# Reordering the conv layer's stacked projection from V, K, Q to Q, V, K, with its bias column loaded by separate DMAs

A Trainium2 kernel in raw Bass, reviewed for correctness before it was run.

## The reference

~~~python
import numpy as np
import jax
import jax.numpy as jnp
def _softmax(x, axis=-1):
    return jax.nn.softmax(x, axis=axis)
def _gelu(x):
    return jax.nn.gelu(x, approximate=True)
def _silu(x):
    return jax.nn.silu(x)
def _sigmoid(x):
    return jax.nn.sigmoid(x)
def _layernorm(x, axis=-1, eps=1e-05):
    m = jnp.mean(x, axis=axis, keepdims=True)
    v = jnp.var(x, axis=axis, keepdims=True)
    return (x - m) / jnp.sqrt(v + eps)
def _scatter_add(tgt, idx, src, axis=0):
    return tgt.at[idx].add(src)
def _segment_sum(src, seg, n):
    return jax.ops.segment_sum(src, seg, n)
kernel_name = 'mk_conv_attn_hybrid_d2_conv_nchw512_r2_37b21f'
def setup_inputs(seed: int=0):
    np.random.seed(seed)
    _w = jnp.asarray
    def _rec_inputs():
        import jax
        import jax.numpy as jnp
        _gk = jax.random.key(seed)
        x = -0.000125 + 0.9999 * jax.random.normal(jax.random.fold_in(_gk, 1), (16, 256, 32, 32), jnp.float32)
        return x
    x = _rec_inputs()
    def _L0_conv_setup():
        import jax, jax.numpy as jnp
        import numpy as np
        def conv1x1(x, W, b):
            return jnp.einsum('bchw,oc->bohw', x, W) + b[None, :, None, None]
        key = jax.random.key(seed)
        ks = jax.random.split(key, 10)
        B, C, H, W = (16, 256, 32, 32)
        c = C // 8
        s_in = 1.0 / np.sqrt(C)
        s_c = 1.0 / np.sqrt(c)
        return {'x': jax.random.normal(ks[0], (B, C, H, W), dtype=jnp.float32), 'Wq': jax.random.normal(ks[1], (c, C), dtype=jnp.float32) * s_in, 'bq': jax.random.normal(ks[2], (c,), dtype=jnp.float32) * 0.01, 'Wk': jax.random.normal(ks[3], (c, C), dtype=jnp.float32) * s_in, 'bk': jax.random.normal(ks[4], (c,), dtype=jnp.float32) * 0.01, 'Wv': jax.random.normal(ks[5], (c, C), dtype=jnp.float32) * s_in, 'bv': jax.random.normal(ks[6], (c,), dtype=jnp.float32) * 0.01, 'Wo': jax.random.normal(ks[7], (C, c), dtype=jnp.float32) * s_c, 'bo': jax.random.normal(ks[8], (C,), dtype=jnp.float32) * 0.01, 'gamma': jax.random.uniform(ks[9], (1,), dtype=jnp.float32)}
    _L0_conv_all = _L0_conv_setup()
    _L0_conv_in = {k: v for k, v in _L0_conv_all.items() if k in ('Wq', 'bq', 'Wk', 'bk', 'Wv', 'bv', 'Wo', 'bo', 'gamma')}
    del _L0_conv_all
    def _L1_attn_setup():
        import jax, jax.numpy as jnp
        import numpy as np
        B, S, D = (2, 1024, 256)
        H = 8
        G = 4
        LAMBDA_INIT = 0.2
        EPS = 1e-05
        key = jax.random.key(seed)
        ks = jax.random.split(key, 16)
        n = jax.random.normal
        return {'x': n(ks[0], (B, S, D), jnp.float32), 'K1_w': n(ks[1], (D, D), jnp.float32) * 0.02, 'K1_b': n(ks[2], (D,), jnp.float32) * 0.02, 'Q1_w': n(ks[3], (D, D), jnp.float32) * 0.02, 'K2_w': n(ks[4], (D, D), jnp.float32) * 0.02, 'K2_b': n(ks[5], (D,), jnp.float32) * 0.02, 'Q2_w': n(ks[6], (D, D), jnp.float32) * 0.02, 'V_w': n(ks[7], (D, D), jnp.float32) * 0.02, 'lambda_q1': n(ks[8], (H, 1), jnp.float32), 'lambda_k1': n(ks[9], (H, 1), jnp.float32), 'lambda_q2': n(ks[10], (H, 1), jnp.float32), 'lambda_k2': n(ks[11], (H, 1), jnp.float32), 'gn_w': jnp.ones((D,), jnp.float32), 'gn_b': jnp.zeros((D,), jnp.float32), 'out_w': n(ks[12], (D, D), jnp.float32) * 0.02, 'out_b': n(ks[13], (D,), jnp.float32) * 0.02}
    _L1_attn_all = _L1_attn_setup()
    _L1_attn_in = {k: v for k, v in _L1_attn_all.items() if k in ('K1_w', 'K1_b', 'Q1_w', 'K2_w', 'K2_b', 'Q2_w', 'V_w', 'lambda_q1', 'lambda_k1', 'lambda_q2', 'lambda_k2', 'gn_w', 'gn_b', 'out_w', 'out_b')}
    del _L1_attn_all
    def _L1_ffn_setup():
        import jax, jax.numpy as jnp
        import numpy as np
        B, T, D = (4, 512, 256)
        E, TOP_K, H = (8, 2, 128)
        key = jax.random.key(seed)
        ks = jax.random.split(key, 8)
        s = 0.02
        return {'x': jax.random.normal(ks[0], (B, T, D), dtype=jnp.float32), 'router': jax.random.normal(ks[1], (D, E), dtype=jnp.float32) * s, 'shared_gate': jax.random.normal(ks[2], (D, H), dtype=jnp.float32) * s, 'shared_up': jax.random.normal(ks[3], (D, H), dtype=jnp.float32) * s, 'shared_down': jax.random.normal(ks[4], (H, D), dtype=jnp.float32) * s, 'W_gate': jax.random.normal(ks[5], (E, D, H), dtype=jnp.float32) * s, 'W_up': jax.random.normal(ks[6], (E, D, H), dtype=jnp.float32) * s, 'W_down': jax.random.normal(ks[7], (E, H, D), dtype=jnp.float32) * s}
    _L1_ffn_all = _L1_ffn_setup()
    _L1_ffn_in = {k: v for k, v in _L1_ffn_all.items() if k in ('router', 'shared_gate', 'shared_up', 'shared_down', 'W_gate', 'W_up', 'W_down')}
    del _L1_ffn_all
    return {'x': x, 'L0_conv_Wq': _L0_conv_in['Wq'], 'L0_conv_bq': _L0_conv_in['bq'], 'L0_conv_Wk': _L0_conv_in['Wk'], 'L0_conv_bk': _L0_conv_in['bk'], 'L0_conv_Wv': _L0_conv_in['Wv'], 'L0_conv_bv': _L0_conv_in['bv'], 'L0_conv_Wo': _L0_conv_in['Wo'], 'L0_conv_bo': _L0_conv_in['bo'], 'L0_conv_gamma': _L0_conv_in['gamma'], 'L1_attn_K1_w': _L1_attn_in['K1_w'], 'L1_attn_K1_b': _L1_attn_in['K1_b'], 'L1_attn_Q1_w': _L1_attn_in['Q1_w'], 'L1_attn_K2_w': _L1_attn_in['K2_w'], 'L1_attn_K2_b': _L1_attn_in['K2_b'], 'L1_attn_Q2_w': _L1_attn_in['Q2_w'], 'L1_attn_V_w': _L1_attn_in['V_w'], 'L1_attn_lambda_q1': _L1_attn_in['lambda_q1'], 'L1_attn_lambda_k1': _L1_attn_in['lambda_k1'], 'L1_attn_lambda_q2': _L1_attn_in['lambda_q2'], 'L1_attn_lambda_k2': _L1_attn_in['lambda_k2'], 'L1_attn_gn_w': _L1_attn_in['gn_w'], 'L1_attn_gn_b': _L1_attn_in['gn_b'], 'L1_attn_out_w': _L1_attn_in['out_w'], 'L1_attn_out_b': _L1_attn_in['out_b'], 'L1_ffn_router': _L1_ffn_in['router'], 'L1_ffn_shared_gate': _L1_ffn_in['shared_gate'], 'L1_ffn_shared_up': _L1_ffn_in['shared_up'], 'L1_ffn_shared_down': _L1_ffn_in['shared_down'], 'L1_ffn_W_gate': _L1_ffn_in['W_gate'], 'L1_ffn_W_up': _L1_ffn_in['W_up'], 'L1_ffn_W_down': _L1_ffn_in['W_down']}
def reference(x, L0_conv_Wq, L0_conv_bq, L0_conv_Wk, L0_conv_bk, L0_conv_Wv, L0_conv_bv, L0_conv_Wo, L0_conv_bo, L0_conv_gamma, L1_attn_K1_w, L1_attn_K1_b, L1_attn_Q1_w, L1_attn_K2_w, L1_attn_K2_b, L1_attn_Q2_w, L1_attn_V_w, L1_attn_lambda_q1, L1_attn_lambda_k1, L1_attn_lambda_q2, L1_attn_lambda_k2, L1_attn_gn_w, L1_attn_gn_b, L1_attn_out_w, L1_attn_out_b, L1_ffn_router, L1_ffn_shared_gate, L1_ffn_shared_up, L1_ffn_shared_down, L1_ffn_W_gate, L1_ffn_W_up, L1_ffn_W_down):
    import jax
    import jax.numpy as jnp
    def _L0_conv_ref(x, Wq, bq, Wk, bk, Wv, bv, Wo, bo, gamma):
        import jax, jax.numpy as jnp
        import numpy as np
        def conv1x1(x, W, b):
            return jnp.einsum('bchw,oc->bohw', x, W) + b[None, :, None, None]
        B, C, H, W = x.shape
        c = Wq.shape[0]
        N = H * W
        queries = conv1x1(x, Wq, bq).reshape(B, c, N)
        keys = conv1x1(x, Wk, bk).reshape(B, N, c)
        attn = jax.nn.softmax(jnp.einsum('bcn,bnd->bcd', queries, keys), axis=-1)
        values = conv1x1(x, Wv, bv).reshape(B, c, N)
        out = jnp.einsum('bcd,bdn->bcn', attn, values).reshape(B, c, H, W)
        out = conv1x1(out, Wo, bo)
        return out * gamma + x
    def _L1_attn_ref(x, K1_w, K1_b, Q1_w, K2_w, K2_b, Q2_w, V_w, lambda_q1, lambda_k1, lambda_q2, lambda_k2, gn_w, gn_b, out_w, out_b):
        import jax, jax.numpy as jnp
        import numpy as np
        B, S, D = (2, 1024, 256)
        H = 8
        G = 4
        LAMBDA_INIT = 0.2
        EPS = 1e-05
        b, s, d = x.shape
        hd = d // H
        def heads(t):
            return t.reshape(b, s, H, hd).transpose(0, 2, 1, 3)
        q1 = heads(x @ Q1_w.T)
        k1 = heads(x @ K1_w.T + K1_b)
        q2 = heads(x @ Q2_w.T)
        k2 = heads(x @ K2_w.T + K2_b)
        v = heads(x @ V_w.T)
        scale = hd ** 0.5
        a1 = jax.nn.softmax(jnp.einsum('bhqd,bhkd->bhqk', q1, k1) / scale, axis=-1)
        a2 = jax.nn.softmax(jnp.einsum('bhqd,bhkd->bhqk', q2, k2) / scale, axis=-1)
        lam = jnp.exp(lambda_q1 * lambda_k1) - jnp.exp(lambda_q2 * lambda_k2) + LAMBDA_INIT
        attn = a1 - lam.reshape(1, H, 1, 1) * a2
        o = jnp.einsum('bhqk,bhkd->bhqd', attn, v)
        o = o.transpose(0, 2, 1, 3).reshape(b, s, d)
        xc = o.transpose(0, 2, 1).reshape(b, G, d // G, s)
        mu = xc.mean(axis=(2, 3), keepdims=True)
        var = xc.var(axis=(2, 3), keepdims=True)
        xn = ((xc - mu) * jax.lax.rsqrt(var + EPS)).reshape(b, d, s)
        xn = xn * gn_w[None, :, None] + gn_b[None, :, None]
        y = xn.transpose(0, 2, 1) @ out_w.T + out_b
        return y
    def _L1_ffn_ref(x, router, shared_gate, shared_up, shared_down, W_gate, W_up, W_down):
        import jax, jax.numpy as jnp
        import numpy as np
        B, T, D = (4, 512, 256)
        E, TOP_K, H = (8, 2, 128)
        b, t, d = x.shape
        n = b * t
        x_flat = x.reshape(n, d)
        shared_out = jax.nn.silu(x_flat @ shared_gate) * (x_flat @ shared_up) @ shared_down
        probs = jax.nn.softmax(x_flat @ router, axis=-1)
        topk_scores, topk_idx = jax.lax.top_k(probs, TOP_K)
        combine = jnp.zeros((n, E), dtype=x.dtype)
        combine = combine.at[jnp.arange(n)[:, None], topk_idx].set(topk_scores)
        gate = jax.nn.silu(jnp.einsum('nd,edh->enh', x_flat, W_gate))
        up = jnp.einsum('nd,edh->enh', x_flat, W_up)
        y = jnp.einsum('enh,ehd->end', gate * up, W_down)
        routed_out = jnp.einsum('ne,end->nd', combine, y)
        return (shared_out + routed_out).reshape(b, t, d)
    def _gn(v, G=32, eps=1e-05):
        B_, C_, H_, W_ = v.shape
        g = v.reshape(B_, G, C_ // G, H_, W_)
        m = jnp.mean(g, axis=(2, 3, 4), keepdims=True)
        s = jnp.var(g, axis=(2, 3, 4), keepdims=True)
        return ((g - m) / jnp.sqrt(s + eps)).reshape(v.shape)
    def _ln_c(v, eps=1e-06):
        m = jnp.mean(v, axis=1, keepdims=True)
        s = jnp.var(v, axis=1, keepdims=True)
        return (v - m) / jnp.sqrt(s + eps)
    def _ln_t(v, eps=1e-05):
        m = jnp.mean(v, axis=-1, keepdims=True)
        s = jnp.var(v, axis=-1, keepdims=True)
        return (v - m) / jnp.sqrt(s + eps)
    def _to_tokens(v):
        B_, C_, H_, W_ = v.shape
        return v.reshape(B_, C_, H_ * W_).transpose(0, 2, 1)
    def _from_tokens(t, like):
        B_, C_, H_, W_ = like.shape
        return t.transpose(0, 2, 1).reshape(B_, C_, H_, W_)
    x = _L0_conv_ref(x, L0_conv_Wq, L0_conv_bq, L0_conv_Wk, L0_conv_bk, L0_conv_Wv, L0_conv_bv, L0_conv_Wo, L0_conv_bo, L0_conv_gamma)
    t = _to_tokens(x)
    t = t + _L1_attn_ref(_ln_t(t), L1_attn_K1_w, L1_attn_K1_b, L1_attn_Q1_w, L1_attn_K2_w, L1_attn_K2_b, L1_attn_Q2_w, L1_attn_V_w, L1_attn_lambda_q1, L1_attn_lambda_k1, L1_attn_lambda_q2, L1_attn_lambda_k2, L1_attn_gn_w, L1_attn_gn_b, L1_attn_out_w, L1_attn_out_b)
    t = t + _L1_ffn_ref(_ln_t(t), L1_ffn_router, L1_ffn_shared_gate, L1_ffn_shared_up, L1_ffn_shared_down, L1_ffn_W_gate, L1_ffn_W_up, L1_ffn_W_down)
    x = _from_tokens(t, x)
    return x
_drawn_inputs = setup_inputs
def setup_inputs(seed=0):
    import zlib
    import numpy as np
    out = dict(_drawn_inputs(seed))
    spreads = {'L1_attn_gn_w': (1.0, 0.2), 'L1_attn_gn_b': (0.0, 0.318)}
    factors = {'L0_conv_bq': 2.896,
     'L0_conv_bk': 8.0,
     'L1_attn_K1_b': 8.0,
     'L1_attn_K2_b': 8.0,
     'L1_attn_out_b': 3.146,
     'L1_ffn_router': 8.0,
     'L1_ffn_shared_gate': 5.525,
     'L1_ffn_shared_up': 5.416,
     'L1_ffn_shared_down': 5.456,
     'L1_ffn_W_gate': 8.0,
     'L1_ffn_W_up': 8.0,
     'L1_ffn_W_down': 8.0}
    for name, (base, spread) in spreads.items():
        noise = np.random.default_rng([zlib.crc32(name.encode()), seed]).standard_normal(out[name].shape)
        drawn = base * np.exp(spread * noise) if base else spread * noise
        out[name] = jnp.asarray(drawn.astype(out[name].dtype))
    for name, factor in factors.items():
        out[name] = (out[name] * factor).astype(out[name].dtype)
    return out
~~~

## The kernel before

This version passed the check below.

Parts that the change does not touch are left out, as marked.

~~~python
from contextlib import ExitStack
import numpy as np
import concourse.bass as bass
from concourse import mybir
F32 = mybir.dt.float32
F32R = mybir.dt.float32r
ACT = mybir.ActivationFunctionType
ALU = mybir.AluOpType
AX = mybir.AxisListType
P = 128
B, C, N = 16, 256, 1024
CT = C // P
NT = N // P
HALF = 512
NH = N // HALF
CR = 32
NR = N // P
HEADS, HD = 8, 32
UNITS = 2 * HEADS
SCALE = float(HD) ** -0.5
E, HID = 8, 128
NE = E + 1
CQ = 256
AUX = 96
KS = AUX + 2
NST, NP, NS = 3, 4, 2
PAIRS = NT // 2
SUM_GROUPS = ((0, 1, 2), (3, 4, 5), (6, 7))
ALONE = ()
GROUPS = len(SUM_GROUPS)
ADDED_KT = tuple(kt for group in SUM_GROUPS for kt in group[1:])
LN_EPS = 1e-5
W_QK = 0
W_V = W_QK + 4 * CT * C
W_O = W_V + CT * C
W_R = W_O + CT * C
W_GU = W_R + CT * E
W_DOWN = W_GU + NE * 2 * CT * HID
W_SEL = W_DOWN + NE * C
W_SPLIT = W_SEL + E
F_QKV = 0
F_WO = F_QKV + CT * 3 * CR
F_ID = F_WO + C
F_BLK = F_ID + P
F_IDX = F_BLK + P
F_VEC = F_IDX + NT * E
(V_BVK, V_BO, V_GAM, V_K1B, V_K2B, V_GNW, V_GNB, V_OUTB, V_LAM) = (
    0, 1, 3, 4, 6, 8, 10, 12, 14)
F_ALL = F_VEC + V_LAM + 32
def adds(tile):
    u, kt = divmod(tile, NT)
    upto = max([kt] + [group[1] for group in SUM_GROUPS if kt == group[0]])
    return len(ADDED_KT) * u + sum(at <= upto for at in ADDED_KT)
def ones_after(u, pair):
    late = {2: (u, 0), 0: (u - 1, 1), 1: (u - 1, 2)}.get(pair)
    return [late] if late and late[0] >= 0 else []
AHEAD = NT + 4
PROJ_BESIDE = ((5, 1), (5, 2), (5, 3), (6, 0))
def back_bank(i, k):
    return (0, 1, 4, 5)[k] if i else (k + 2) % 4
def ring_order():
    before = [("proj", t) for t in range(4)] + [("score", 0, q) for q in range(NT)] + [("turn", 0)]
    before += [("score", *divmod(n, NT)) for n in range(NT, AHEAD)]
    beside = {}
    for u in range(UNITS):
        for pair in range(PAIRS):
            beside[u, pair] = [("turn", u + 1)] if 2 * pair == 2 * NT - AHEAD and u + 1 < UNITS else []
# ... lines 68 to 74 left out
BEFORE, BESIDE = ring_order()
RING = BEFORE + [item for place in sorted(BESIDE) for item in BESIDE[place]]
RING_AT = {item: n for n, item in enumerate(RING)}
SLOT_USES = [len(range(s, UNITS, NST)) for s in range(NST)]
STACK_DMAS, AUX_DMAS = 5, 2
DVE_STEPS = 144
RECIP_AT, HEAD_AT = (4, 5), 6
RECIPS = len(RECIP_AT)
FIRST_STEPS = 14
def build(nc, x, w_split, w_full, out):
    ctx = ExitStack()
    with ctx:
        def sb(name, shape, dt=F32):
            return ctx.enter_context(nc.sbuf_tensor(name, shape, dt))
        def sem(name):
            return ctx.enter_context(nc.semaphore(name))
# ... lines 91 to 94 left out
        gbo = sb("gamma_bo", [P, CT])
        nlam = sb("minus_lambda", [P, HEADS])
        xin = sb("x_tile", [P, CT, N])
        res = sb("residual", [P, CT, N])
        xh = sb("act_hi", [P, CT, N], F32R)
        xl = sb("act_lo", [P, CT, N], F32R)
        stage = sb("stage", [P, 2, 4, N])
        stack = sb("stack", [P, NST, 2, N], F32R)
        probs = sb("probs", [P, NP, N])
        psums = sb("prob_sums", [P, NS, N])
        vt = sb("v_tokens", [P, NT, C])
        ocm = xin
        oh = sb("o_head", [P, 2, CQ])
        rec = sb("recip_sum", [P, CQ])
        comb_t = stack[:, NST - 1, 0, :]
        nm = sb("minus_max", [P, 2, NT])
        mrow = sb("max_rows", [NT, 2, P], F32R)
        small = sb("small", [P, 160])
        route = sb("route", [P, 6, NT * E])
        ot = route[:, 0:4, :].rearrange("p a n -> p (a n)")
        flat = stage[:, :, :, :].rearrange("p a t n -> p (a t n)")
        xt = flat[:, 0:NT * C].rearrange("p (t c) -> p t c", t=NT)
        vkq_sb = flat[0:3 * CR, 4096:4096 + N]
        vk_sb = vkq_sb[0:2 * CR, :]
        qt_sb = flat[:, 5120:5120 + NR * CR].rearrange("p (r c) -> p r c", r=NR)
        kt_sb = flat[:, 5376:5376 + NR * CR].rearrange("p (r c) -> p r c", r=NR)
        a2_sb = flat[0:CR, 5632:5632 + C]
        at_sb = flat[0:CR, 5888:5888 + 5 * CR].rearrange("p (a c) -> p a c", a=5)
        on_sb = flat[:, 0:CT * N].rearrange("p (t n) -> p t n", t=CT)
        raw_rest = probs[:, :, :].rearrange("p s n -> p (s n)")[:, 0:W_SPLIT - W_DOWN]
        th = flat[:, 0:2 * HALF].rearrange("p (s n) -> p s n", s=2)
        hid = flat[:, 1024:1024 + 2 * HALF].rearrange("p (s n) -> p s n", s=2)
        hh, hl = (stack[:, slot, 0, :].rearrange("p (s n) -> p s n", s=2) for slot in range(2))
        gu = flat[:, 2048:2048 + HALF]
        guu = flat[:, 2560:2560 + HALF]
        lrow = flat[:, 3072:3072 + N]
        last_out = flat[:, 3072:3072 + CT * HALF].rearrange("p (t n) -> p t n", t=CT)
        ps = ctx.enter_context(nc.psum_tensor("psum", [P, 8, HALF], F32))
        def wide(slot):
            return ps[:, 2 - 2 * slot:4 - 2 * slot, :]
        def ident():
            return wf[:, F_ID:F_ID + P]
        def vec(c, n=1, rows=P):
            return wf[0:rows, F_VEC + c:F_VEC + c + n]
        def conv_small(c):
# ... lines 140 to 155 left out
        proj_hi = sem("proj_hi")
        stack_in = [sem(f"stack_in{s}") for s in range(NST)]
        aux_in = [sem(f"aux_in{s}") for s in range(NST)]
        st_full, p_ready, pv_done = sem("st_filled"), sem("probs_ready"), sem("pv_done")
        sum_pool, ones_done = sem("sum_by_pool"), sem("ones_done")
        o_free, oh_ready = sem("o_free"), sem("o_head_ready")
        o_in = [sem(f"o_in{s}") for s in range(2)]
        g_stat, g_full, g_var, g_sd, g_coef = sem("gn_stat"), sem("gn_filled"), sem("gn_var"), sem("gn_sd"), sem("gn_coefficients")
        on_ready, on_hi, on_lo = sem("on_ready"), sem("on_hi"), sem("on_lo")
        y1_full, y1_ready = sem("y1_filled"), sem("y1_ready")
        r_full, r_rows, r_z, r_exp, r_comb = sem("router_filled"), sem("router_rows"), sem("router_z"), sem("router_exp"), sem("combine_ready")
        cb_full, cb_hi, cb_lo = sem("combine_filled"), sem("combine_hi"), sem("combine_lo")
        f_full, f_th, f_hid, f_hi, f_lo, f_down, f_out = (
            sem("ffn_filled"), sem("ffn_tanh"), sem("ffn_hidden"), sem("ffn_hidden_hi"), sem("ffn_hidden_lo"), sem("ffn_down"), sem("ffn_out"))
        block = ctx.enter_context(nc.Block())
        @block.sync
        def _(sp):
            sp.dma_start(wf[:, :], w_full).then_inc(full_in, 16)
            sp.dma_start(flat[:, 0:W_DOWN], w_split[:, 0:W_DOWN]).then_inc(raw_in, 16)
            sp.dma_start(raw_rest, w_split[:, W_DOWN:W_SPLIT]).then_inc(raw_in, 16)
            sp.dma_start(xin[:, :, :], x[0].rearrange("(t p) n -> p t n", p=P)).then_inc(x_in, 16)
            def load_keys(n):
                sp.wait_ge(vk_ready, n * NH + NH)
                sp.dma_start(kt_sb.rearrange("p r c -> p (r c)"), vk_sb[CR:2 * CR, :]
                             .rearrange("p (a n) -> p a n", a=4)).then_inc(kt_in, 16)
            load_keys(0)
            def batch(b, following):
                def load_stack(u):
                    s, rows, m = u % NST, slice(HD * (u // 2 % 4), HD * (u // 2 % 4) + HD), u % 2
                    st = stack[:, s, :, :].bitcast(F32)
                    q_parts = ((st[HD:2 * HD, 0, :], stage[rows, 1, 2 * m, :]),
                               (st[2 * HD:3 * HD, 0, :], stage[rows, 0, 2 * m, :]))
                    k_parts = ((st[0:HD, :, :], stage[rows, 0, 2 * m:2 * m + 2, :]),
                               (st[HD:2 * HD, 1, :], stage[rows, 0, 2 * m + 1, :]),
                               (st[2 * HD:3 * HD, 1, :], stage[rows, 1, 2 * m + 1, :]))
                    for t, parts in ((2 * m, q_parts), (2 * m + 1, k_parts)):
                        if u < 2:
                            sp.wait_ge(ring_free, b * len(RING) + RING_AT["proj", t] + 1)
                        elif u >= NST and t == 2 * m:
                            sp.wait_ge(st_full, b * 2 * UNITS * NT + (u - NST + 1) * 2 * NT)
                        for dst, src in parts:
                            sp.dma_start(dst, src).then_inc(stack_in[s], 16)
                def load_aux(u):
                    sp.wait_ge(ring_free, b * len(RING) + RING_AT["turn", u] + 1)
                    for part in range(2):
                        sp.dma_start(stack[AUX + part:AUX + part + 1, u % NST, 0, :].bitcast(F32)
                                     .rearrange("p (t n) -> p t n", t=NT),
                                     mrow[:, part, :].bitcast(F32)).then_inc(aux_in[u % NST], 16)
                def save_head(h):
                    sp.wait_ge(oh_ready, b * HEADS + h + 1)
                    for c in range(4):
                        sp.dma_start(ocm[HD * (h % 4):HD * (h % 4) + HD, h // 4, c * CQ:(c + 1) * CQ],
# ... lines 208 to 218 left out
                save_head(HEADS - 1)
                sp.wait_ge(on_lo, b * NH * CT + NH * CT)
                sp.dma_start(xin[:, :, :], x[following].rearrange("(t p) n -> p t n", p=P)).then_inc(x_in, 16)
                load_keys(b + 1)
                for half in range(NH):
                    sp.wait_ge(f_out, b * NH * CT + CT + CT * (half + 1))
                    cols = slice(half * HALF, (half + 1) * HALF)
                    sp.dma_start(out[b].rearrange("(t p) n -> p t n", p=P)[:, :, cols],
# ... lines 227 to 229 left out
            batch(B - 1, B - 1)
            sp.wait_ge(y_out[0], B * 16)
            sp.wait_ge(y_out[1], (B + 1) * 16)
        @block.gpsimd
        def _(pool):
# ... lines 235 to 245 left out
                        total = psums[:, n % NS, :]
                        for kt in group[1:]:
                            k = u * NT + kt
                            pool.wait_ge(p_ready, b * 2 * UNITS * NT + 2 * k + 2)
                            if kt == group[1] and n >= NS:
                                pool.wait_ge(ones_done, b * UNITS * GROUPS + n - NS + 1)
                            if kt > group[1]:
                                pool.wait_ge(sum_pool, b * UNITS * len(ADDED_KT) + adds(k) - 1)
                            first = probs[:, (k - 1) % NP, :] if kt == group[1] else total
                            nc.gpsimd.tensor_tensor(total, first, probs[:, k % NP, :], ALU.add).then_inc(sum_pool, 1)
                        if g == 0 and u % 2 and u >= 3:
                            add_head((u - 3) // 2)
                add_head(HEADS - 1)
        @block.scalar
        def _(act):
            act.wait_ge(raw_in, 32)
            nc.scalar.activation(wh[:, 0:W_DOWN], flat[:, 0:W_DOWN], ACT.Copy).then_inc(setup, 1)
            nc.scalar.activation(wh[:, W_DOWN:W_SPLIT], raw_rest, ACT.Copy).then_inc(setup, 1)
            act.wait_ge(full_in, 16)
            act.wait_ge(setup_step, 2)
            nc.scalar.activation(small[:, 16:32], small[:, 0:16], ACT.Exp).then_inc(setup_step, 1)
            def conv_vk(n, half):
                act.wait_ge(vk_full, n * NH + half + 1)
                nc.scalar.activation(vkq_sb[:, half * HALF:(half + 1) * HALF], ps[0:3 * CR, 2 + half, :],
                                     ACT.Identity, bias=vec(V_BVK, rows=3 * CR)).then_inc(vk_ready, 1)
            def conv_exp(n):
                act.wait_ge(a_max, n + 1)
                nc.scalar.activation(at_sb[:, 0, :], ps[0:CR, 7, C:C + CR], ACT.Exp, bias=conv_small(0),
                                     accum_out=conv_small(1)).then_inc(a_exp, 1)
            act.wait_ge(setup, 6)
            conv_vk(0, 0)
            conv_vk(0, 1)
            conv_exp(0)
            def normalise(n, i):
                act.wait_ge(t_var, n * 2 + i + 1)
                nc.scalar.activation(small[:, 64:72], small[:, 56:64], ACT.Sqrt).then_inc(t_sd, 1)
                act.wait_ge(t_rs, n * 2 + i + 1)
                for k in range(2):
                    for tt in (2 * k, 2 * k + 1):
                        last = nc.scalar.activation(
                            xt[:, tt, :], ps[:, 6 + k, (tt % 2) * C:(tt % 2 + 1) * C], ACT.Identity,
                            bias=small[:, 80 + tt:81 + tt], scale=small[:, 72 + tt:73 + tt])
                    last.then_inc(n_act, 1)
            normalise(0, 0)
            with act.Fori(0, B) as b:
                def layer_norm(i):
                    for k in range(4):
                        act.wait_ge(back_full, b * 8 + 4 * i + k + 1)
                        cols = slice((k // 2) * HALF, (k // 2 + 1) * HALF)
                        nc.scalar.activation(xh[:, k % 2, cols], ps[:, back_bank(i, k), :], ACT.Copy).then_inc(back_hi, 1)
                layer_norm(0)
                def project(n):
                    g, t = divmod(n, 4)
                    act.wait_ge(ring_full, b * len(RING) + RING_AT["proj", n] + 1)
                    dst = stage[:, 0, t, :].bitcast(F32R)
                    src = wide(RING_AT["proj", n] % 2).rearrange("p h n -> p (h n)")
# ... lines 302 to 306 left out
                    ins.then_inc(proj_hi, 1)
                act.wait_ge(y_out[1], b * 16 + 16)
                for t in range(4):
                    project(t)
                for k in range(4):
                    act.wait_ge(v_full, b * 4 + k + 1)
                    nc.scalar.activation(vt[:, 2 * k:2 * k + 2, :],
                                         ps[:, 4 + k, :].rearrange("p (t c) -> p t c", t=2),
                                         ACT.Copy).then_inc(v_ready, 1)
                for u in range(UNITS):
                    for kt in range(NT):
                        k = u * NT + kt
                        if k >= NP:
                            act.wait_ge(pv_done, b * UNITS * NT + k - NP + 1)
                            if k == NP or adds(k - NP) > adds(k - NP - 1):
                                act.wait_ge(sum_pool, b * UNITS * len(ADDED_KT) + adds(k - NP))
                        for half in range(2):
                            act.wait_ge(st_full, b * 2 * UNITS * NT + 2 * k + half + 1)
                            nc.scalar.activation(probs[:, k % NP, half * HALF:(half + 1) * HALF],
                                                 ps[:, 4 + half, :], ACT.Exp).then_inc(p_ready, 1)
                        for item in BESIDE[u, kt // 2] if kt % 2 == 0 else []:
                            if item[0] == "proj":
                                if item[1] == 4:
                                    for s in range(NST):
                                        done = len(range(s, 8, NST))
                                        act.wait_ge(stack_in[s], (b * SLOT_USES[s] + done) * STACK_DMAS * 16)
                                project(item[1])
                act.wait_ge(g_var, b + 1)
                nc.scalar.activation(small[:, 104:106], small[:, 102:104], ACT.Sqrt).then_inc(g_sd, 1)
                act.wait_ge(g_coef, b + 1)
                for s in range(2):
                    act.wait_ge(o_in[s], (b + 1) * (HEADS // 2) * 4 * 16)
                for half in range(NH):
                    cols = slice(half * HALF, (half + 1) * HALF)
                    for t in range(CT):
                        nc.scalar.activation(xh[:, t, cols], ocm[:, t, cols], ACT.Identity, scale=small[:, 106 + t:107 + t],
                                             bias=small[:, 108 + t:109 + t]).then_inc(on_hi, 1)
                normalise(b, 1)
                layer_norm(1)
                for half in range(NH):
                    conv_vk(b + 1, half)
                act.wait_ge(r_z, b + 1)
                nc.scalar.activation(route[:, 1, :], route[:, 0, :], ACT.Exp).then_inc(r_exp, 1)
                def hidden_hi(i):
                    act.wait_ge(f_hid, b * NH * NE + i + 1)
                    if i >= 2:
                        act.wait_ge(f_down, b * NH * NE + i - 1)
                    nc.scalar.activation(hh[:, i % 2, :], hid[:, i % 2, :], ACT.Copy).then_inc(f_hi, 1)
                for i in range(NH * NE):
                    if i == 3:
                        nc.scalar.activation(last_out, res[:, :, HALF:N], ACT.Copy).then_inc(res_saved, 1)
                    if i == 1:
                        act.wait_ge(cb_full, b + 1)
                        nc.scalar.activation(comb_t[0:E, :], ps[0:E, 0:2, :].rearrange("p h n -> p (h n)"),
                                             ACT.Copy).then_inc(cb_hi, 1)
                    if i == NE + 1:
                        conv_exp(b + 1)
                    act.wait_ge(f_full, b * NH * NE + i + 1)
                    if i >= 2:
                        act.wait_ge(f_hid, b * NH * NE + i - 1)
                    nc.scalar.activation(th[:, i % 2, :], ps[:, 2 + 3 * (i % 2), :], ACT.Tanh,
                                         scale=0.5).then_inc(f_th, 1)
# ... lines 369 to 373 left out
        def _(dve):
            v = nc.vector
            dve.wait_ge(full_in, 16)
            lam = wf[:, F_VEC + V_LAM:F_VEC + V_LAM + 32].rearrange("p (m a h) -> p m a h", m=2, a=2)
            for m in range(2):
                v.tensor_tensor(small[:, 8 * m:8 * m + 8], lam[:, m, 0, :], lam[:, m, 1, :],
                                ALU.mult).then_inc(setup_step, 1)
            v.tensor_scalar(gbo[:, :], vec(V_BO, 2), vec(V_GAM), None, ALU.mult).then_inc(setup, 1)
            dve.wait_ge(setup_step, 3)
            v.tensor_tensor(small[:, 40:48], small[:, 24:32], small[:, 16:24], ALU.subtract).then_inc(setup_step, 1)
            dve.wait_ge(setup_step, 4)
            v.tensor_scalar(nlam[:, :], small[:, 40:48], -0.2, None, ALU.add).then_inc(setup, 1)
            dve.wait_ge(setup, 4)
            v.tensor_tensor(wl[:, 0:W_DOWN], flat[:, 0:W_DOWN], wh[:, 0:W_DOWN], ALU.subtract).then_inc(setup, 1)
            v.tensor_tensor(wl[:, W_DOWN:W_SEL], raw_rest[:, 0:W_SEL - W_DOWN], wh[:, W_DOWN:W_SEL],
                            ALU.subtract).then_inc(setup, 1)
            dve.wait_ge(setup, 6)
            v.memset(small[:, 1:2], 0.0).then_inc(f_out, CT)
            v.memset(small[:, 0:1], 0.0).then_inc(y_out[1], 16)
            def conv_q(n):
                dve.wait_ge(q_full, n + 1)
                v.tensor_copy(qt_sb, ps[:, 7, 0:NR * CR].rearrange("p (r c) -> p r c", r=NR)).then_inc(q_ready, 1)
            def conv_max(n):
                dve.wait_ge(a_full, n + 1)
                v.tensor_reduce(conv_small(0), ps[0:CR, 7, C:C + CR], AX.X, ALU.max, negate=True).then_inc(a_max, 1)
            def conv_probs(n):
                dve.wait_ge(a_exp, n + 1)
                v.reciprocal(conv_small(2), conv_small(1)).then_inc(a_rec, 1)
                dve.wait_ge(a_rec, n + 1)
                v.tensor_scalar(at_sb[:, 1:5, :], at_sb[:, 0:1, :].broadcast_to([CR, 4, CR]), conv_small(2),
                                None, ALU.mult).then_inc(a_ready, 1)
            def conv_wo(n):
                dve.wait_ge(a2_full, n + 1)
                v.tensor_scalar(a2_sb, ps[0:CR, 7, 0:C], vec(V_GAM, rows=CR), None, ALU.mult).then_inc(a2_ready, 1)
            def residual(n, half):
                cols = slice(half * HALF, (half + 1) * HALF)
                for t in range(CT):
                    k = CT * half + t
                    dve.wait_ge(c_full, n * 4 + 1 + k)
                    v.scalar_tensor_tensor(res[:, t, cols], ps[:, 2 + k, :], gbo[:, t:t + 1], xin[:, t, cols],
                                           ALU.add, ALU.add).then_inc(x_used, 1)
            conv_q(0)
            conv_max(0)
            conv_probs(0)
            conv_wo(0)
            for half in range(NH):
                residual(0, half)
            taken = [0]
            def link_from(base, ins):
                taken[0] += 1
                ins.then_inc(step, 1)
                dve.wait_ge(step, base + taken[0])
# ... lines 426 to 443 left out
            def normalise(n, i, base):
                dve.wait_ge(t_sd, n * 2 + i + 1)
                link_from(base, v.reciprocal(small[:, 72:80], small[:, 64:72]))
                v.scalar_tensor_tensor(small[:, 80:88], small[:, 40:48], -0.5, small[:, 72:80],
                                       ALU.mult, ALU.mult).then_inc(t_rs, 1)
                dve.wait_ge(t_rs, n * 2 + i + 1)
                for k in range(2, 4):
# ... lines 451 to 458 left out
            with dve.Fori(0, B) as b:
# ... lines 460 to 470 left out
                def ring_step(item):
# ... lines 472 to 482 left out
                    elif item[0] == "score":
                        _, u, q = item
                        v.tensor_reduce(nm[:, u % 2, q:q + 1], flat_in, AX.X, ALU.max,
                                        negate=True).then_inc(ring_free, 1)
                    else:
                        u = item[1]
# ... lines 489 to 503 left out
                def head_out(u):
                    h, bank = u // 2, 6 + u % 2
                    dve.wait_ge(step, base + taken[0])
                    if u % 2 == 0:
                        if h >= 2:
                            dve.wait_ge(o_in[h % 2], (b * (HEADS // 2) + h // 2) * 4 * 16)
                        v.tensor_tensor(oh[:, h % 2, :], ps[:, bank, 0:CQ], rec[:, :], ALU.mult).then_inc(o_free, 1)
                    else:
                        if h:
                            dve.wait_ge(oh_ready, b * HEADS + h)
                        v.scalar_tensor_tensor(ot[:, :], ps[:, bank, 0:CQ], nlam[:, h:h + 1], rec[:, :],
                                               ALU.mult, ALU.mult).then_inc(o_free, 1)
                def head_statistics(h):
                    dve.wait_ge(oh_ready, b * HEADS + h + 1)
# ... lines 518 to 550 left out
                for side in range(2):
                    rows = slice(64 * side, 64 * side + 64)
                    v.tensor_copy(small[rows, 96:100], groups[rows, :, side]).then_inc(step, 1)
                    taken[0] += 1
                dve.wait_ge(step, base + taken[0])
                link(v.tensor_tensor(small[:, 100:102], small[:, 96:98], small[:, 96:98], ALU.mult))
                link(v.tensor_tensor(small[:, 100:102], small[:, 98:100], small[:, 100:102], ALU.subtract))
                v.tensor_scalar(small[:, 102:104], small[:, 100:102], LN_EPS, None, ALU.add).then_inc(g_var, 1)
                dve.wait_ge(g_sd, b + 1)
                link(v.reciprocal(small[:, 106:108], small[:, 104:106]))
                link(v.tensor_tensor(small[:, 106:108], small[:, 106:108], vec(V_GNW, 2), ALU.mult))
                link(v.tensor_tensor(small[:, 108:110], small[:, 96:98], small[:, 106:108], ALU.mult))
                v.tensor_tensor(small[:, 108:110], vec(V_GNB, 2), small[:, 108:110], ALU.subtract).then_inc(g_coef, 1)
                dve.wait_ge(g_coef, b + 1)
                for s in range(2):
                    dve.wait_ge(o_in[s], (b + 1) * (HEADS // 2) * 4 * 16)
                for half in range(NH):
                    cols = slice(half * HALF, (half + 1) * HALF)
                    for t in range(CT):
                        v.tensor_scalar(on_sb[:, t, cols], ocm[:, t, cols], small[:, 106 + t:107 + t],
                                        small[:, 108 + t:109 + t], ALU.mult, ALU.add).then_inc(on_ready, 1)
                    for t in range(CT):
                        dve.wait_ge(on_ready, b * NH * CT + half * CT + t + 1)
# ... lines 574 to 609 left out
                link(v.tensor_tensor(r3(2), r3(2), r3(3), ALU.add))
                v.tensor_tensor(r3(5), r3(2), r3(0), ALU.mult).then_inc(r_comb, 1)
                def hidden_lo(i):
                    dve.wait_ge(f_hi, b * NH * NE + i + 1)
# ... lines 614 to 620 left out
                for i in range(NH * NE):
# ... lines 622 to 640 left out
                    if e == 0:
                        v.scalar_tensor_tensor(hid[:, i % 2, :], gu, 0.5, ps[:, bank + 1, :],
                                               ALU.mult, ALU.mult).then_inc(f_hid, 1)
                    else:
                        link(v.tensor_tensor(guu, gu, ps[:, bank + 1, :], ALU.mult))
                        v.tensor_tensor(hid[:, i % 2, :], guu, ps[:, bank + 2, :], ALU.mult).then_inc(f_hid, 1)
                    if i:
                        hidden_lo(i - 1)
# ... lines 649 to 657 left out
                sum_out(1)
                assert taken[0] == DVE_STEPS, taken[0]
        @block.tensor
        def _(pe):
            mm = nc.tensor.matmul
            def split_mm(dst, w, wn, act_cols, first=True, last=True):
                n, ins = 0, None
                for kt in range(CT):
                    for wt, xx in ((wh, xh), (wl, xh), (wh, xl)):
                        ins = mm(dst, wt[:, w + kt * wn[0]:w + kt * wn[0] + wn[1]], xx[:, kt, act_cols],
                                 start=(first and n == 0), stop=(last and n == 3 * CT - 1))
                        n += 1
                return ins
            pe.wait_ge(full_in, 16)
            pe.wait_ge(setup, 6)
            pe.wait_ge(filled, 2)
            wqvk = wf[:, F_QKV:F_QKV + CT * 3 * CR].rearrange("p (t w) -> p t w", t=CT)
            def conv_q(n):
                rows = slice(2 * CR, 3 * CR)
                qr = vkq_sb[rows, :].rearrange("p (m r) -> p r m", r=NR)
                for r in range(NR):
                    last = nc.tensor.transpose(ps[:, 7, r * CR:(r + 1) * CR], qr[:, r, :],
                                               wf[rows, F_ID + 2 * CR:F_ID + 3 * CR])
                last.then_inc(q_full, 1)
            def conv_vk(n, half):
                if half == 0:
                    pe.wait_ge(x_in, n * 16 + 16)
                for kt in range(CT):
                    last = mm(ps[0:3 * CR, 2 + half, :], wqvk[:, kt, :],
                              xin[:, kt, half * HALF:(half + 1) * HALF], start=(kt == 0), stop=(kt == CT - 1))
                last.then_inc(vk_full, 1)
            def conv_scores(n):
                pe.wait_ge(q_ready, n + 1)
                pe.wait_ge(kt_in, n * 16 + 16)
                for r in range(NR):
                    last = mm(ps[0:CR, 7, C:C + CR], qt_sb[:, r, :], kt_sb[:, r, :], start=(r == 0), stop=(r == NR - 1))
                last.then_inc(a_full, 1)
            def conv_wo(n):
                pe.wait_ge(a_ready, n + 1)
                mm(ps[:, 7, 0:C], at_sb[:, 1:5, :].rearrange("p a c -> p (a c)"), wf[0:CR, F_WO:F_WO + C],
                   start=True, stop=True).then_inc(a2_full, 1)
            def conv_last(k):
                mm(ps[:, 2 + k, :], a2_sb[:, (k % 2) * P:(k % 2 + 1) * P],
                   vk_sb[0:CR, (k // 2) * HALF:(k // 2 + 1) * HALF], start=True, stop=True).then_inc(c_full, 1)
            for half in range(NH):
                conv_vk(0, half)
            pe.wait_ge(vk_ready, NH)
            conv_q(0)
            conv_scores(0)
            conv_wo(0)
            pe.wait_ge(a2_ready, 1)
            for k in range(4):
                conv_last(k)
            def tokens(n, i):
                for tt in range(NT):
                    if tt % 4 == 0:
                        pe.wait_ge((x_used, y1_ready)[i], n * 4 + tt // 2 + 2)
                    for ct in range(CT):
                        last = nc.tensor.transpose(ps[:, 4 + (tt // 2 + 2) % 4, (tt % 2) * C + ct * P:(tt % 2) * C + ct * P + P],
                                                   res[:, ct, tt * P:(tt + 1) * P], ident())
                    if tt % 2:
                        last.then_inc(t_full, 1)
            tokens(0, 0)
            with pe.Fori(0, B) as b:
# ... lines 722 to 797 left out
                for u in range(UNITS):
                    s = u % NST
                    pe.wait_ge(aux_in[s], (b * SLOT_USES[s] + u // NST + 1) * AUX_DMAS * 16)
                    for pair in range(PAIRS):
                        for kt in (2 * pair, 2 * pair + 1):
                            k = u * NT + kt
                            for half in range(NH):
                                if k >= 1:
                                    pe.wait_ge(p_ready, b * 2 * UNITS * NT + 2 * k + half - 1)
                                mm(ps[:, 4 + half, :], stack[0:KS, s, 1, kt * P:(kt + 1) * P],
                                   stack[0:KS, s, 0, half * HALF:(half + 1) * HALF], start=True,
                                   stop=True).then_inc(st_full, 1)
                            if kt % 2 == 0:
                                for item in BESIDE[u, pair]:
# ... lines 812 to 820 left out
                pe.wait_ge(g_stat, b + 1)
                mm(ps[:, 0, 0:8], wf[:, F_BLK:F_BLK + P], small[:, 88:96], start=True, stop=True).then_inc(g_full, 1)
                for k in range(4):
                    half = k // 2
                    pe.wait_ge(on_lo, b * NH * CT + CT * half + CT)
                    split_mm(ps[:, k, :], W_O + (k % 2) * P, (C, P),
                             slice(half * HALF, (half + 1) * HALF)).then_inc(y1_full, 1)
                layer_norm(1)
                for half in range(NH):
# ... lines 830 to 849 left out
                for i in range(NH * NE):
                    half, e = divmod(i, NE)
                    cols = slice(half * HALF, (half + 1) * HALF)
                    if i == 0:
                        pe.wait_ge(vk_ready, b * NH + 2 * NH)
                    if i == NE + 1:
                        conv_scores(b + 1)
# ... lines 857 to 870 left out
                    if i == NE + 2:
                        pe.wait_ge(a2_ready, b + 2)
                    if e:
                        last = mm(ps[:, bank + 2, :], wh[:, W_SEL + e - 1:W_SEL + e].broadcast_to([P, P]), comb_t[:, cols],
# ... lines 875 to 889 left out
def kernel(**inputs):
# ... lines 891 to 893 left out
    def by_rows(w):
        return w.reshape(CT, P, -1).transpose(1, 0, 2).reshape(P, -1)
    def spread(vec):
        return np.broadcast_to(vec.reshape(1, -1), (P, vec.size))
    def column(vec):
        return vec.reshape(-1, P).T
    def pad(w):
        return np.concatenate([w, np.zeros((P - w.shape[0], w.shape[1]), np.float32)])
    L0, L1, L2 = "L0_conv_", "L1_attn_", "L1_ffn_"
    parts = [by_rows(a[L1 + n].T) for n in ("Q1_w", "K1_w", "Q2_w", "K2_w", "V_w", "out_w")]
    parts.append(by_rows(a[L2 + "router"]))
    parts += [by_rows(a[L2 + "shared_gate"]), by_rows(a[L2 + "shared_up"])]
    for e in range(E):
        parts += [by_rows(a[L2 + "W_gate"][e]), by_rows(a[L2 + "W_up"][e])]
    parts += [a[L2 + "shared_down"]] + [a[L2 + "W_down"][e] for e in range(E)]
    sel = np.zeros((P, E), np.float32)
    for e in range(E):
        sel[e, e] = sel[32 + e, e] = 0.5
    parts.append(sel)
    w_split = np.ascontiguousarray(np.concatenate(parts, 1))
    qvk = np.concatenate([a[L0 + "Wv"].T, a[L0 + "Wk"].T, a[L0 + "Wq"].T], 1)
    blk = np.full((P, P), 1 / (4 * P), np.float32)
    idx = np.tile(E - np.arange(E, dtype=np.float32), (P, NT))
    full = [by_rows(qvk)]
    full += [pad(a[L0 + "Wo"].T), np.eye(P, dtype=np.float32), blk, idx]
    full += [pad(np.concatenate([a[L0 + n] for n in ("bv", "bk", "bq")])[:, None]), column(a[L0 + "bo"]),
             spread(a[L0 + "gamma"]), column(a[L1 + "K1_b"]), column(a[L1 + "K2_b"]), column(a[L1 + "gn_w"]),
             column(a[L1 + "gn_b"]), column(a[L1 + "out_b"])]
    full += [spread(a[L1 + "lambda_" + n]) for n in ("q1", "k1", "q2", "k2")]
    w_full = np.ascontiguousarray(np.concatenate(full, 1))
    arrays = {"x_dram": np.ascontiguousarray(a["x"].reshape(B, C, N)), "w_split_dram": w_split,
              "w_full_dram": w_full}
    nc = bacc.Bacc("TRN2", target_bir_lowering=False, num_devices=1)
    args = [nc.dram_tensor(k, w.shape, mybir.dt.from_np(w.dtype), kind="ExternalInput").ap()
            for k, w in arrays.items()]
    out = nc.dram_tensor("y_dram", (B, C, N), F32, kind="ExternalOutput").ap()
    build(nc, *args, out)
    r = run_bass_kernel_spmd(nc, [arrays], core_ids=[0])
    return r.results[0]["y_dram"].reshape(B, C, 32, 32)
~~~

## The change

The three 1x1 projections of the conv attention share one stacked weight and one [96, N] result. The change stacks them as Q, V, K, so that Q is transposed from partitions 0–31, V feeds the last matmul from partitions 32–63, and K leaves by DMA from partitions 64–95. The folded output weight `a2_sb` moves to partitions 32–63 to sit beside V. The bias column is assembled in `small[0:96, 36:37]` by two small DMAs, with `bq` carried as an extra row-spread vector at the end of `w_full`.

~~~diff
--- before.py
+++ after.py
@@ -43,11 +43,11 @@
 F_ID = F_WO + C
 F_BLK = F_ID + P
 F_IDX = F_BLK + P
 F_VEC = F_IDX + NT * E
-(V_BVK, V_BO, V_GAM, V_K1B, V_K2B, V_GNW, V_GNB, V_OUTB, V_LAM) = (
-    0, 1, 3, 4, 6, 8, 10, 12, 14)
-F_ALL = F_VEC + V_LAM + 32
+(V_BVK, V_BO, V_GAM, V_K1B, V_K2B, V_GNW, V_GNB, V_OUTB, V_LAM, V_BQ) = (
+    0, 1, 3, 4, 6, 8, 10, 12, 14, 46)
+F_ALL = F_VEC + V_BQ + CR
 def adds(tile):
     u, kt = divmod(tile, NT)
     upto = max([kt] + [group[1] for group in SUM_GROUPS if kt == group[0]])
     return len(ADDED_KT) * u + sum(at <= upto for at in ADDED_KT)
@@ -109,17 +109,17 @@
         comb_t = stack[:, NST - 1, 0, :]
         nm = sb("minus_max", [P, 2, NT])
         mrow = sb("max_rows", [NT, 2, P], F32R)
         small = sb("small", [P, 160])
+        bqvk = small[0:3 * CR, 36:37]
         route = sb("route", [P, 6, NT * E])
         ot = route[:, 0:4, :].rearrange("p a n -> p (a n)")
         flat = stage[:, :, :, :].rearrange("p a t n -> p (a t n)")
         xt = flat[:, 0:NT * C].rearrange("p (t c) -> p t c", t=NT)
-        vkq_sb = flat[0:3 * CR, 4096:4096 + N]
-        vk_sb = vkq_sb[0:2 * CR, :]
+        qvk_sb = flat[0:3 * CR, 4096:4096 + N]
         qt_sb = flat[:, 5120:5120 + NR * CR].rearrange("p (r c) -> p r c", r=NR)
         kt_sb = flat[:, 5376:5376 + NR * CR].rearrange("p (r c) -> p r c", r=NR)
-        a2_sb = flat[0:CR, 5632:5632 + C]
+        a2_sb = flat[CR:2 * CR, 5632:5632 + C]
         at_sb = flat[0:CR, 5888:5888 + 5 * CR].rearrange("p (a c) -> p a c", a=5)
         on_sb = flat[:, 0:CT * N].rearrange("p (t n) -> p t n", t=CT)
         raw_rest = probs[:, :, :].rearrange("p s n -> p (s n)")[:, 0:W_SPLIT - W_DOWN]
         th = flat[:, 0:2 * HALF].rearrange("p (s n) -> p s n", s=2)
@@ -170,14 +170,17 @@
         block = ctx.enter_context(nc.Block())
         @block.sync
         def _(sp):
             sp.dma_start(wf[:, :], w_full).then_inc(full_in, 16)
+            sp.dma_start(bqvk[0:CR], w_full[0:1, F_VEC + V_BQ:F_VEC + V_BQ + CR].rearrange("o c -> c o"), allow_slow_non_contiguous=True).then_inc(full_in, 16)
+            sp.dma_start(bqvk[CR:3 * CR], w_full[0:2 * CR, F_VEC + V_BVK:F_VEC + V_BVK + 1],
+                         allow_slow_non_contiguous=True).then_inc(full_in, 16)
             sp.dma_start(flat[:, 0:W_DOWN], w_split[:, 0:W_DOWN]).then_inc(raw_in, 16)
             sp.dma_start(raw_rest, w_split[:, W_DOWN:W_SPLIT]).then_inc(raw_in, 16)
             sp.dma_start(xin[:, :, :], x[0].rearrange("(t p) n -> p t n", p=P)).then_inc(x_in, 16)
             def load_keys(n):
                 sp.wait_ge(vk_ready, n * NH + NH)
-                sp.dma_start(kt_sb.rearrange("p r c -> p (r c)"), vk_sb[CR:2 * CR, :]
+                sp.dma_start(kt_sb.rearrange("p r c -> p (r c)"), qvk_sb[2 * CR:3 * CR, :]
                              .rearrange("p (a n) -> p a n", a=4)).then_inc(kt_in, 16)
             load_keys(0)
             def batch(b, following):
                 def load_stack(u):
@@ -260,15 +263,15 @@
         def _(act):
             act.wait_ge(raw_in, 32)
             nc.scalar.activation(wh[:, 0:W_DOWN], flat[:, 0:W_DOWN], ACT.Copy).then_inc(setup, 1)
             nc.scalar.activation(wh[:, W_DOWN:W_SPLIT], raw_rest, ACT.Copy).then_inc(setup, 1)
-            act.wait_ge(full_in, 16)
+            act.wait_ge(full_in, 48)
             act.wait_ge(setup_step, 2)
             nc.scalar.activation(small[:, 16:32], small[:, 0:16], ACT.Exp).then_inc(setup_step, 1)
             def conv_vk(n, half):
                 act.wait_ge(vk_full, n * NH + half + 1)
-                nc.scalar.activation(vkq_sb[:, half * HALF:(half + 1) * HALF], ps[0:3 * CR, 2 + half, :],
-                                     ACT.Identity, bias=vec(V_BVK, rows=3 * CR)).then_inc(vk_ready, 1)
+                nc.scalar.activation(qvk_sb[:, half * HALF:(half + 1) * HALF], ps[0:3 * CR, 2 + half, :],
+                                     ACT.Identity, bias=bqvk).then_inc(vk_ready, 1)
             def conv_exp(n):
                 act.wait_ge(a_max, n + 1)
                 nc.scalar.activation(at_sb[:, 0, :], ps[0:CR, 7, C:C + CR], ACT.Exp, bias=conv_small(0),
                                      accum_out=conv_small(1)).then_inc(a_exp, 1)
@@ -403,9 +406,9 @@
                 v.tensor_scalar(at_sb[:, 1:5, :], at_sb[:, 0:1, :].broadcast_to([CR, 4, CR]), conv_small(2),
                                 None, ALU.mult).then_inc(a_ready, 1)
             def conv_wo(n):
                 dve.wait_ge(a2_full, n + 1)
-                v.tensor_scalar(a2_sb, ps[0:CR, 7, 0:C], vec(V_GAM, rows=CR), None, ALU.mult).then_inc(a2_ready, 1)
+                v.tensor_scalar(a2_sb, ps[CR:2 * CR, 7, 0:C], wf[CR:2 * CR, F_VEC + V_GAM:F_VEC + V_GAM + 1], None, ALU.mult).then_inc(a2_ready, 1)
             def residual(n, half):
                 cols = slice(half * HALF, (half + 1) * HALF)
                 for t in range(CT):
                     k = CT * half + t
@@ -672,13 +675,12 @@
             pe.wait_ge(setup, 6)
             pe.wait_ge(filled, 2)
             wqvk = wf[:, F_QKV:F_QKV + CT * 3 * CR].rearrange("p (t w) -> p t w", t=CT)
             def conv_q(n):
-                rows = slice(2 * CR, 3 * CR)
-                qr = vkq_sb[rows, :].rearrange("p (m r) -> p r m", r=NR)
+                qr = qvk_sb[0:CR, :].rearrange("p (m r) -> p r m", r=NR)
                 for r in range(NR):
                     last = nc.tensor.transpose(ps[:, 7, r * CR:(r + 1) * CR], qr[:, r, :],
-                                               wf[rows, F_ID + 2 * CR:F_ID + 3 * CR])
+                                               wf[0:CR, F_ID:F_ID + CR])
                 last.then_inc(q_full, 1)
             def conv_vk(n, half):
                 if half == 0:
                     pe.wait_ge(x_in, n * 16 + 16)
@@ -697,9 +699,9 @@
                 mm(ps[:, 7, 0:C], at_sb[:, 1:5, :].rearrange("p a c -> p (a c)"), wf[0:CR, F_WO:F_WO + C],
                    start=True, stop=True).then_inc(a2_full, 1)
             def conv_last(k):
                 mm(ps[:, 2 + k, :], a2_sb[:, (k % 2) * P:(k % 2 + 1) * P],
-                   vk_sb[0:CR, (k // 2) * HALF:(k // 2 + 1) * HALF], start=True, stop=True).then_inc(c_full, 1)
+                   qvk_sb[CR:2 * CR, (k // 2) * HALF:(k // 2 + 1) * HALF], start=True, stop=True).then_inc(c_full, 1)
             for half in range(NH):
                 conv_vk(0, half)
             pe.wait_ge(vk_ready, NH)
             conv_q(0)
@@ -910,17 +912,17 @@
     for e in range(E):
         sel[e, e] = sel[32 + e, e] = 0.5
     parts.append(sel)
     w_split = np.ascontiguousarray(np.concatenate(parts, 1))
-    qvk = np.concatenate([a[L0 + "Wv"].T, a[L0 + "Wk"].T, a[L0 + "Wq"].T], 1)
+    qvk = np.concatenate([a[L0 + "Wq"].T, a[L0 + "Wv"].T, a[L0 + "Wk"].T], 1)
     blk = np.full((P, P), 1 / (4 * P), np.float32)
     idx = np.tile(E - np.arange(E, dtype=np.float32), (P, NT))
     full = [by_rows(qvk)]
     full += [pad(a[L0 + "Wo"].T), np.eye(P, dtype=np.float32), blk, idx]
-    full += [pad(np.concatenate([a[L0 + n] for n in ("bv", "bk", "bq")])[:, None]), column(a[L0 + "bo"]),
+    full += [pad(np.concatenate([a[L0 + "bv"], a[L0 + "bk"]])[:, None]), column(a[L0 + "bo"]),
              spread(a[L0 + "gamma"]), column(a[L1 + "K1_b"]), column(a[L1 + "K2_b"]), column(a[L1 + "gn_w"]),
              column(a[L1 + "gn_b"]), column(a[L1 + "out_b"])]
-    full += [spread(a[L1 + "lambda_" + n]) for n in ("q1", "k1", "q2", "k2")]
+    full += [spread(a[L1 + "lambda_" + n]) for n in ("q1", "k1", "q2", "k2")] + [spread(a[L0 + "bq"])]
     w_full = np.ascontiguousarray(np.concatenate(full, 1))
     arrays = {"x_dram": np.ascontiguousarray(a["x"].reshape(B, C, N)), "w_split_dram": w_split,
               "w_full_dram": w_full}
     nc = bacc.Bacc("TRN2", target_bir_lowering=False, num_devices=1)
~~~

## The check

The check is the build for the chip, then a run in the instruction-level simulator with its race detector on. The run must end, and the outputs must be finite and agree with the reference within bounds. The ways it can end:

A. it passes
B. a data race: two accesses to the same memory (SBUF, PSUM or DRAM) that nothing orders, a PSUM bank conflict among them
C. a semaphore race: a wait that different increments can meet, or an increment or clear that is not ordered with a wait and can change what the wait sees
D. deadlock or hang: instructions wait on each other for ever, whether the build finds the cycle, the simulator stops, or the run times out
E. NaN or inf turns up in an output or on the way
F. wrong values: finite, but they differ from the reference by more than the check allows
G. a read of memory that was never written or still holds another tile's data, or an access out of bounds
H. the build refuses the kernel: no space, an operand or instruction that the hardware rules do not allow, or a check of the builder such as low-precision accumulation
I. the chip stops the program with an error

## The review, before the run

**Layout of the new stack.** `qvk` is now `Wq, Wv, Wk`, so rows 0–31 are Q, 32–63 V and 64–95 K.
- `conv_q` reads `qvk_sb[0:CR]` with identity `wf[0:CR, F_ID:F_ID+CR]`, which is the matching diagonal block.
- `load_keys` reads `qvk_sb[2*CR:3*CR]`, which is K.
- `conv_last` takes `a2_sb` and `qvk_sb[CR:2*CR]`, both starting at partition 32, so the contraction rows line up.

All safe.

**`a2_sb` on partitions 32–63.** `conv_wo` on PE multiplies by `at_sb[:, 1:5, :]`, four equal copies of the 32 attention columns. `ps[32:64, 7, 0:C]` therefore repeats `ps[0:32, 7, 0:C]`. Gamma is spread over all 128 rows, so `wf[CR:2*CR, ...V_GAM]` holds it. The columns of `flat` are unchanged, and `qt_sb` and `kt_sb` already use all partitions of that region, so the existing ordering should carry over.

**Bias values.** `V_BQ = 46 = V_LAM + 32`, and `F_ALL` grows by `CR`. `bq` is the last appended block. `pad([bv, bk])` gives rows 0–63, which land in `bqvk[32:96]`. The order matches Q, V, K.

**Lifetime of `small[:, 36]`.** It is loaded once and read in every batch. Visible users of `small` are 0:32, 40:48 and 56:110, and none touches column 36. `conv_small` and the token statistics are not shown, so a small risk remains.

**Semaphore `full_in`: the place that deserves the least trust.** Before, one DMA incremented it, and 16 meant that `wf` had landed. Now three DMAs each add 16 with no wait between them: `wf`, `bqvk[0:CR]` and `bqvk[CR:3*CR]`. The total is 48.

ScalarE was raised to `act.wait_ge(full_in, 48)`, so the bias read in `conv_vk` is covered. Two waits were not raised:
- `dve.wait_ge(full_in, 16)` at the top of the vector block
- `pe.wait_ge(full_in, 16)` at the top of the tensor block

A value of 16 no longer identifies a DMA. `wf` is 128 rows of about 846 floats, roughly 430 KB. The other two move 32 and 64 floats. A mix of partial completions from all three can bring the count to 16 while `wf` is still arriving. The Trainium skill's "DMA: Bandwidth & Descriptors" says that DMAs on one queue do not complete in order. It also warns that two in flight on one semaphore can satisfy a wait early.

On VectorE the consequence is direct. Right after the wait it multiplies the lambda columns of `wf` and computes `gbo` from `vec(V_BO, 2)` and `vec(V_GAM)`. Nothing else orders those reads after the load.

On TensorE the data is safe through a longer path. `setup` reaches 6 only after `nlam`, which needs `setup_step` 4. That follows the ScalarE `Exp` issued after `full_in` 48. Its own wait at 16 is still ambiguous.

The other DMA semaphores that are visible keep the discipline that this one lost. `raw_in` has two DMAs and is awaited at 32. `stack_in`, `aux_in` and `o_in` are awaited at full totals. `y_out` has one semaphore per half. A race detector that asks which increments a wait implies will object to 16 out of 48.

**Build.** The [32,1] source read from a row uses `allow_slow_non_contiguous=True`; if the builder refuses the form, that comes first. Operand partitions start at 0, 32 or 64, which is legal.

**Deadlock and numerics.** No wait exceeds its increments: 48 is reached exactly. The arithmetic is unchanged apart from row placement.

Chances: A 11%, B 9%, C 66%, D 1%, E 1%, F 4%, G 2%, H 6%, I 0%.

Forecast: C

## The result

The version failed with a semaphore race.

~~~text
SemaphoreRace: DVE (I-3163) waits for semaphore $101 full_weights_in >= 16, which can be met by SP (I-52) (incremented it to 16) and also by SP (I-54) (incremented it to 48): on hardware the wait may pass after either.
~~~

## The repair

A later version passed the same check. Against the failing version:

~~~diff
--- before.py
+++ after.py
@@ -370,19 +370,19 @@
                     nc.scalar.activation(th[:, i % 2, :], ps[:, 2 + 3 * (i % 2), :], ACT.Tanh,
                                          scale=0.5).then_inc(f_th, 1)
                     if i:
                         hidden_hi(i - 1)
                 hidden_hi(NH * NE - 1)
                 normalise(b + 1, 0)
         @block.vector
         def _(dve):
             v = nc.vector
-            dve.wait_ge(full_in, 16)
+            dve.wait_ge(full_in, 48)
             lam = wf[:, F_VEC + V_LAM:F_VEC + V_LAM + 32].rearrange("p (m a h) -> p m a h", m=2, a=2)
             for m in range(2):
                 v.tensor_tensor(small[:, 8 * m:8 * m + 8], lam[:, m, 0, :], lam[:, m, 1, :],
                                 ALU.mult).then_inc(setup_step, 1)
             v.tensor_scalar(gbo[:, :], vec(V_BO, 2), vec(V_GAM), None, ALU.mult).then_inc(setup, 1)
             dve.wait_ge(setup_step, 3)
             v.tensor_tensor(small[:, 40:48], small[:, 24:32], small[:, 16:24], ALU.subtract).then_inc(setup_step, 1)
             dve.wait_ge(setup_step, 4)
             v.tensor_scalar(nlam[:, :], small[:, 40:48], -0.2, None, ALU.add).then_inc(setup, 1)
@@ -665,19 +665,19 @@
             mm = nc.tensor.matmul
             def split_mm(dst, w, wn, act_cols, first=True, last=True):
                 n, ins = 0, None
                 for kt in range(CT):
                     for wt, xx in ((wh, xh), (wl, xh), (wh, xl)):
                         ins = mm(dst, wt[:, w + kt * wn[0]:w + kt * wn[0] + wn[1]], xx[:, kt, act_cols],
                                  start=(first and n == 0), stop=(last and n == 3 * CT - 1))
                         n += 1
                 return ins
-            pe.wait_ge(full_in, 16)
+            pe.wait_ge(full_in, 48)
             pe.wait_ge(setup, 6)
             pe.wait_ge(filled, 2)
             wqvk = wf[:, F_QKV:F_QKV + CT * 3 * CR].rearrange("p (t w) -> p t w", t=CT)
             def conv_q(n):
                 qr = qvk_sb[0:CR, :].rearrange("p (m r) -> p r m", r=NR)
                 for r in range(NR):
                     last = nc.tensor.transpose(ps[:, 7, r * CR:(r + 1) * CR], qr[:, r, :],
                                                wf[0:CR, F_ID:F_ID + CR])
                 last.then_inc(q_full, 1)
~~~

## Which parts matter

Each of these was run through the same check:

- only the part of the repair at lines 379 to 379 (from `dve.wait_ge(full_in, 16)`) of the failing version: failed with a semaphore race ("SemaphoreRace: PE (I-4862) waits for semaphore $101 full_weights_in >= 16, which can be met by SP (I-52) (incremented it to 16) and also by SP (I-54) (incremented it to 48): on hardware the wait may pass after either.")
- only the part of the repair at lines 674 to 674 (from `pe.wait_ge(full_in, 16)`) of the failing version: failed with a semaphore race, as before

## Why

**The fault.** Before the change, one DMA on SP incremented `full_in`: the load of `wf[:, :]`. A count of 16 therefore meant that `wf` had landed. The change adds two more DMAs on the same semaphore, for `bqvk[0:CR]` and `bqvk[CR:3 * CR]`, each with `.then_inc(full_in, 16)`. SP issues all three in a row with no wait between them, so the total is 3 × 16 = 48.

Only ScalarE was moved to the new total, with `act.wait_ge(full_in, 48)`. Two waits kept the old number: `dve.wait_ge(full_in, 16)` at the top of the vector block and `pe.wait_ge(full_in, 16)` at the top of the tensor block. With three unordered increments in flight, 16 no longer names one of them.

**The message.** The checker reports the VectorE wait for `full_weights_in >= 16`. One SP instruction brought the count to 16, which by the count is the first DMA, the load of `wf`. Another brought it to 48, which is the third, the second bias DMA. Either may be the one that lets the wait pass, and only the first stands for what VectorE needs.

**What each engine risked.** VectorE reads `wf` directly after its wait: the lambda columns for `small[:, 8 * m:8 * m + 8]`, then `vec(V_BO, 2)` and `vec(V_GAM)` for `gbo`. No other wait orders those reads after the load.

TensorE is different. Its next line is `pe.wait_ge(setup, 6)`.
- `setup` gets two increments from the `wh` copies, one from `gbo`, one from `nlam` and two from the `wl` subtractions, so 6 needs all of them.
- `nlam` waits for `setup_step` 4.
- That depends on the ScalarE `Exp`, which is issued after `act.wait_ge(full_in, 48)`.

By the visible lines, TensorE's reads of `wf` already came after all three DMAs. Its wait at 16 was ambiguous in itself, and the checker refuses the ambiguous wait whether or not a later wait covers the data.

**The repair.** It has two lines, and both are needed. With only the VectorE line changed, the run failed with the same message against PE. With only the TensorE line changed, it failed on a semaphore race as before. With both at 48 the check passed.

At 48 every increment that `full_in` will ever get is required, so no smaller set of them can meet the wait. On VectorE this is a real cure: it puts the missing order between the load of `wf` and its readers. On TensorE it makes the wait unambiguous; by the path above it adds no order that the data lacked.

Nothing else in the change had to be altered. The new stacking order, the move of `a2_sb` to partitions 32–63, the shifted operands and the slow-access DMAs are all in the version that passed.

**What remains open.** Putting the two bias DMAs on a semaphore of their own, awaited by ScalarE alone, would also leave 16 unambiguous on `full_in`; not run. The runs do not show whether the early VectorE reads would in fact have returned stale data.

## On a chip

It could do harm: the Trainium skill's "DMA: Bandwidth & Descriptors" says that DMAs sharing a semaphore can fill each other's count, and reports stale reads on trn2 from this. Here VectorE could compute `gbo` and the lambda products from a `wf` of about 433 KB that is still arriving, and `gbo` and `nlam` are then used in every batch. That the TensorE wait is harmless for the data rests on the visible `setup` chain; no chip run is shown.

## The review in hindsight

The review named the cause and the letter. The deciding step was to count increments on `full_in` after the change ("The total is 48") and then go through every wait on that semaphore: "Two waits were not raised". It listed both lines that the repair later changed.

It also separated the two engines correctly. VectorE reads `wf` at once, while TensorE's data is covered through `setup` 6, yet "Its own wait at 16 is still ambiguous". The run with only the VectorE line repaired bears that out, since the checker then objected to PE.

It put C well above B (66% against 9%), and it expected an objection from a race detector "that asks which increments a wait implies". The build doubt about the `[32,1]` source was reasonable to carry as a small chance, and the later pass closed it.

## What to carry to other kernels

When a DMA is added to an existing semaphore, list every wait on that semaphore on every engine and check that each one asks for a total that needs every unordered increment that may be in flight at that point. Raising only the wait of the engine that needs the new data can leave the old waits ambiguous. A wait can be refused for its ambiguity even where a later wait already orders the data. DMAs issued one after another on a queue do not give their increments an order to rely on.
